# A change to a kernel

A Trainium2 kernel in Tile for eight cores. Each change is traced through the code before it is run; then its result is given, and at the end why.

## The inputs

From the reference program:

~~~python
kernel_name = 'mk_seq_preln_d1_jaxref_r4_bf00db'
~~~

The reference program's inputs, by name, type and shape, before any split over the cores:

~~~text
L0_attn_x: bfloat16 [1, 4096, 256]
L0_attn_rms_w: bfloat16 [256]
L0_attn_W_in: bfloat16 [256, 1024]
L0_attn_conv_w: bfloat16 [512, 1, 4]
L0_attn_conv_b: bfloat16 [512]
L0_attn_W_x: bfloat16 [512, 544]
L0_attn_W_dt: bfloat16 [512, 512]
L0_attn_A_log: bfloat16 [512, 16]
L0_attn_W_out: bfloat16 [512, 256]
L0_ffn_w1: bfloat16 [8, 256, 704]
L0_ffn_w3: bfloat16 [8, 256, 704]
L0_ffn_w2: bfloat16 [8, 704, 256]
~~~

## The kernel

This version passes the check below.

~~~python
import numpy as np
from contextlib import ExitStack
import concourse.tile as tile
from concourse import mybir, bass
from concourse.masks import make_identity
ALU = mybir.AluOpType
AF = mybir.ActivationFunctionType
BF = mybir.dt.bfloat16
F32 = mybir.dt.float32
G8 = [list(range(8))]
EPS = 1e-5
T = 512
H = 256
NS = 8
NCH = 8
def input_shard_spec():
    return {"L0_attn_A_log": (("core_a", "core_b"), "hbm")}
def kernel(tc, ins, outs):
    nc = tc.nc
    x_d = ins["L0_attn_x"]
    out = outs[0]
    tri = np.zeros((8, 8), np.float32)
    for r in range(8):
        tri[r, :r] = 1.0
    tri_d = nc.inline_tensor(tri, name="tri")
    with ExitStack() as st:
        const = st.enter_context(tc.tile_pool(name="const", bufs=1))
        work = st.enter_context(tc.tile_pool(name="work", bufs=2))
        dram = st.enter_context(tc.tile_pool(name="dram", bufs=1, space=bass.MemoryType.DRAM))
        ps_ = st.enter_context(tc.tile_pool(name="psum", bufs=1, space=bass.MemoryType.PSUM))
        big = st.enter_context(tc.tile_pool(name="big", bufs=2))
        sm = st.enter_context(tc.tile_pool(name="sm", bufs=2))
        def psum(tag, dtype=F32, shape=(128, T)):
            return ps_.tile(list(shape), dtype, name="ps_" + tag, tag=tag, bufs=2 if tag in ("A", "bx") else 1)
        fb = [big.tile([128, 4608], BF, name=f"fb{i}", tag="ffw", bufs=4) for i in range(4)]
        xb = big.tile([128, 2048], BF, name="xb", tag="wT")
        gb = [big.tile([128, 2048], BF, name=f"gb{i}", tag="G") for i in range(2)]
        dts = big.tile([128, 8, T], BF, name="dts", tag="ae", bufs=3)
        uTs = big.tile([128, 8, T], BF, name="uTs", tag="ae", bufs=3)
        def carve(buf, off, shape):
            v = buf[:, off:off + int(np.prod(shape))]
            pat = {1: "p a -> p a", 2: "p (a b) -> p a b", 3: "p (a b c) -> p a b c"}[len(shape)]
            return v.rearrange(pat, **dict(zip("abc"[:len(shape)], shape)))
        pid = nc.sync.partition_id()
        x_sb = carve(xb, 0, (4, 256))
        nc.sync.dma_start(out=x_sb.rearrange("i (pb par) d -> i pb (par d)", pb=2),
                          in_=x_d[0, bass.ds(pid * T, T), :].rearrange("(pb i par) d -> i pb (par d)", pb=2, par=2))
        xh_sb = carve(xb, 1024, (256,))
        nc.vector.memset(xh_sb, 0.0)
        nc.sync.dma_start(out=xh_sb[0:3, :], in_=x_d[0, bass.ds((pid + 7) % 8 * T + (T - 3), 3), :])
        def load(eng, t, src):
            eng.dma_start(out=t, in_=src)
            return t
        kp = "(k p) c -> p k c"
        wx = carve(fb[0], 0, (4, 544))
        wx_d = ins["L0_attn_W_x"][:, :].rearrange(kp, p=128)
        load(nc.scalar, wx[:, 0:2], wx_d[:, 0:2])
        alog = load(nc.scalar, const.tile([128, NS], BF, name="alog")[:], ins["L0_attn_A_log"][:, :])
        cw = load(nc.scalar, const.tile([128, 4, 4], BF, name="cw")[:], ins["L0_attn_conv_w"][:, :, :].rearrange("(b p) o k -> p b (o k)", p=128))
        load(nc.scalar, wx[:, 2:4], wx_d[:, 2:4])
        rmsw = load(nc.scalar, const.tile([128, 2], BF, name="rmsw")[:], ins["L0_attn_rms_w"][:].rearrange("(k p) -> p k", p=128))
        cb = load(nc.scalar, const.tile([128, 4], BF, name="cb")[:], ins["L0_attn_conv_b"][:].rearrange("(b p) -> p b", p=128))
        msk = const.tile([128, 8], F32, name="msk")
        nc.sync.dma_start(out=msk[:], in_=tri_d[bass.ds(pid, 1), :].rearrange("a b -> (a b)").partition_broadcast(128))
        wdt = load(nc.sync, carve(fb[0], 2176, (4, 512)), ins["L0_attn_W_dt"][:, :].rearrange(kp, p=128))
        win = load(nc.sync, carve(fb[1], 0, (2, 1024)), ins["L0_attn_W_in"][:, :].rearrange(kp, p=128))
        xF = const.tile([128, 4, 256], BF, name="xF")
        xv = x_d[0].rearrange("(m kk r t) d -> kk r t m d", m=4, kk=2, r=8)
        for kk in range(2):
            nc.sync.dma_start(out=xF[kk * 64:(kk + 1) * 64], in_=xv[kk, bass.ds(pid, 1)].rearrange("a t m d -> (a t) m d"))
        wo = load(nc.sync, const.tile([128, 4, 256], BF, name="wo")[:], ins["L0_attn_W_out"][:, :].rearrange(kp, p=128))
        ident = const.tile([128, 128], BF, name="ident")
        make_identity(nc, ident[:])
        def diag(o, src, n):
            nc.gpsimd.affine_select(o, src.unsqueeze(2).to_broadcast([128, n, 128]), [[0, n], [1, 128]],
                                    ALU.is_equal, 0.0, base=0, channel_multiplier=-1)
        ord_ = st.enter_context(ExitStack())
        ET = mybir.EngineType
        ord_.enter_context(tc.manual_schedule(engines={ET.Activation, ET.DVE, ET.PE, ET.Pool, ET.SP}))
        half = const.tile([128, 4], F32, name="half")
        nc.vector.memset(half[:], -0.5)
        zero = const.tile([128, T], BF, name="zero")
        nc.vector.memset(zero[:], 0.0)
        def keep_warm(n, tag="m"):
            ps = psum(tag)
            for _ in range(n):
                nc.tensor.matmul(ps[:], zero[:, 0:128], zero[:], start=True, stop=True)
        keep_warm(8)
        warm = const.tile([128, 1], F32, name="warm")
        nc.scalar.activation(warm[:], half[:, 0:1], AF.Exp)
        negA = const.tile([128, NS], F32, name="negA")
        nc.scalar.activation(negA[:], alog, AF.Exp)
        nc.scalar.activation(warm[:], half[:, 0:1], AF.Silu)
        def moments(mv, srcs):
            for b, src in enumerate(srcs):
                stt = work.tile([128, 6], F32, name="stt", tag="stt")
                nc.vector.bn_stats(stt[:], src)
                nc.vector.bn_aggr(mv[:, b, :], stt[:])
        def norm_scale(sc, var):
            nc.vector.tensor_scalar(sc, var, 1.0 + EPS, EPS * EPS, ALU.mult, ALU.add)
            nc.gpsimd.tensor_tensor(sc, sc, half[:, 0:sc.shape[1]], ALU.pow)
        wxT = carve(fb[2], 0, (4, T))
        Mx = carve(fb[3], 0, (4, T))
        for i in range(4):
            tp = psum("A" if i % 2 else "bx", BF)
            for k in range(4):
                nc.tensor.transpose(tp[:, k * 128:(k + 1) * 128], wx[:, k, i * 128:(i + 1) * 128], ident[:])
            nc.scalar.copy(wxT[:, i, :], tp[:])
        keep_warm(4)
        def mx(k, eng):
            ps = psum("g" if k % 2 else "o")
            for i in range(4):
                nc.tensor.matmul(ps[:], wxT[:, i, k * 128:(k + 1) * 128], wdt[:, i, :], start=(i == 0), stop=(i == 3))
            eng(Mx[:, k, :], ps[:])
        srcs = [x_sb[:, b, :] for b in range(4)] + [xh_sb]
        mv = const.tile([128, 5, 2], F32, name="mv")
        sc = const.tile([128, 5], F32, name="sc")
        moments(mv[:, 0:2], srcs[0:2])
        norm_scale(sc[:, 0:2], mv[:, 0:2, 1])
        moments(mv[:, 2:5], srcs[2:5])
        norm_scale(sc[:, 2:5], mv[:, 2:5, 1])
        xn = carve(fb[1], 2048, (5, 256))
        def xnorm(b):
            nc.vector.tensor_scalar(xn[:, b, :], srcs[b], mv[:, b, 0:1], sc[:, b:b + 1], ALU.subtract, ALU.mult)
        xnorm(0)
        xnorm(1)
        rwf = const.tile([128, 2], F32, name="rwf")
        nc.vector.tensor_copy(rwf[:], rmsw)
        cwf = const.tile([128, 4, 4], F32, name="cwf")
        nc.vector.tensor_copy(cwf[:], cw)
        cbf = const.tile([128, 4], F32, name="cbf")
        nc.vector.tensor_copy(cbf[:], cb)
        nc.vector.tensor_scalar(negA[:], negA[:], -1.0, None, ALU.mult)
        nc.vector.tensor_tensor(sc[:, 4:5], sc[:, 4:5], msk[:, 0:1], ALU.mult)
        xnorm(2)
        xnorm(3)
        xnorm(4)
        dcw = carve(fb[2], 2048, (12, 128))
        diag(dcw, cw[:, 0:3].rearrange("p b k -> p (b k)"), 12)
        mvF = const.tile([128, 4, 2], F32, name="mvF")
        scF = const.tile([128, 4], F32, name="scF")
        rsF = const.tile([128, 4], F32, name="rsF")
        diagA = const.tile([128, NS, 128], BF, name="diagA")
        diag(diagA[:], negA[:], NS)
        mx(0, nc.scalar.copy)
        mx(1, nc.scalar.copy)
        moments(mvF[:, 0:2], [xF[:, m, :] for m in range(2)])
        xnT = carve(fb[1], 3328, (2, 3 + T))
        xsp = carve(fb[3], 2048, (4, 3 + T))
        xsT = const.tile([128, 4, 2, H], BF, name="xsT")
        for k in range(2):
            tp = psum("m" if k else "y", BF, (128, T + 128))
            for b in range(5):
                nc.tensor.transpose(tp[:, b * 128:(b + 1) * 128], xn[:, b, k * 128:(k + 1) * 128], ident[:])
            o = xnT[:, k, 3:3 + T].rearrange("p (pb i par) -> p pb par i", pb=2, par=2)
            i = tp[:, 0:T].rearrange("p (pb par i) -> p pb par i", pb=2, par=2)
            if k:
                nc.scalar.mul(o, i, rwf[:, k:k + 1])
                nc.scalar.mul(xnT[:, k, 0:3], tp[:, T:T + 3], rwf[:, k:k + 1])
            else:
                nc.vector.tensor_scalar(o, i, rwf[:, k:k + 1], None, ALU.mult)
                nc.vector.tensor_scalar(xnT[:, k, 0:3], tp[:, T:T + 3], rwf[:, k:k + 1], None, ALU.mult)
        mx(2, nc.vector.tensor_copy)
        ph = psum("m", F32, (128, 4, 4))
        for c in range(4):
            for k in range(2):
                nc.tensor.matmul(ph[:, c, 0:3], win[:, k, c * 128:(c + 1) * 128], xnT[:, k, 0:3], start=(k == 0), stop=(k == 1))
        nc.vector.tensor_copy(xsp[:, :, 0:3], ph[:, :, 0:3])
        moments(mvF[:, 2:3], [xF[:, 2, :]])
        for c in (3, 0, 1, 2):
            ps = psum("bx" if c % 2 else "A")
            for k in range(2):
                nc.tensor.matmul(ps[:], win[:, k, c * 128:(c + 1) * 128], xnT[:, k, 3:3 + T], start=(k == 0), stop=(k == 1))
            if c in (3, 1):
                nc.vector.tensor_copy(xsp[:, c, 3:3 + T], ps[:])
            else:
                nc.scalar.copy(xsp[:, c, 3:3 + T], ps[:])
        mx(3, nc.scalar.copy)
        moments(mvF[:, 3:4], [xF[:, 3, :]])
        norm_scale(scF[:], mvF[:, :, 1])
        nc.vector.tensor_scalar(rsF[:], mvF[:, :, 1], EPS, None, ALU.add)
        nc.gpsimd.tensor_tensor(rsF[:], rsF[:], half[:, 0:4], ALU.pow)
        xnF = carve(gb[0], 0, (4, 256))
        xnFT = carve(gb[1], 0, (2, T))
        xln = const.tile([128, 4, 256], BF, name="xln")
        cv = carve(gb[0], 1024, (2, T))
        nc.vector.tensor_scalar(cv[:, 0, :], xsp[:, 3, 0:T], cwf[:, 3, 0:1], None, ALU.mult)
        for k in range(1, 4):
            nc.vector.tensor_scalar(cv[:, 1, :], xsp[:, 3, k:k + T], cwf[:, 3, k:k + 1], None, ALU.mult)
            nc.vector.tensor_tensor(cv[:, 0, :], cv[:, 0, :], cv[:, 1, :], ALU.add)
        def act_silu(c, src):
            nc.scalar.activation(xsT[:, c], src.rearrange("q (p two) -> q two p", two=2), AF.Silu, bias=cbf[:, c:c + 1])
        for m in range(4):
            nc.vector.tensor_scalar(xnF[:, m, :], xF[:, m, :], mvF[:, m, 0:1], scF[:, m:m + 1], ALU.subtract, ALU.mult)
        for c in range(3):
            ps = psum("A" if c % 2 else "bx")
            for k in range(4):
                nc.tensor.matmul(ps[:], dcw[:, c * 4 + k, :], xsp[:, c, k:k + T], start=(k == 0), stop=(k == 3))
            act_silu(c, ps[:])
            if c == 1:
                act_silu(3, cv[:, 0, :])
        BCs = const.tile([128, 8, 64], BF, name="BCs")
        BCr = const.tile([128, 8, 64], BF, name="BCr")
        dtr = const.tile([128, 8, 3, H], BF, name="dtr")
        uTr = const.tile([128, 8, 4, 128], BF, name="uTr")
        psb = psum("m", F32, (128, 4, 32))
        for b in range(4):
            for k in range(4):
                nc.tensor.matmul(psb[:, b, :], xsT[:, k, b % 2, b // 2 * 128:(b // 2 + 1) * 128], wx[:, k, 512:544], start=(k == 0), stop=(k == 3))
        for j in range(2):
            nc.vector.tensor_copy(BCs[:, j, :].rearrange("p (bc b n) -> p bc b n", bc=2, b=4),
                                  psb[:].rearrange("p b (bc j n) -> p j bc b n", bc=2, j=2)[:, j])
        nc.vector.tensor_copy(BCs[:, 2:8, :].rearrange("p (c j) f -> p c (j f)", c=3),
                              BCs[:, 0:2, :].rearrange("p j f -> p (j f)").unsqueeze(1).to_broadcast([128, 3, 128]))
        def dt(c):
            ps = psum("A" if c % 2 else "bx")
            for k in range(4):
                nc.tensor.matmul(ps[:], Mx[:, k, c * 128:(c + 1) * 128], xsT[:, k].rearrange("p a b -> p (a b)"), start=(k == 0), stop=(k == 3))
            nc.scalar.activation(dts[:, 2 * c, :], ps[:], AF.Softplus)
            nc.vector.tensor_copy(dts[:, 2 * c + 1, :], dts[:, 2 * c, :])
            u = us[c] = work.tile([128, 2, H], BF, name="u", tag="u")
            nc.vector.tensor_tensor(u[:].rearrange("p a b -> p (a b)"), dts[:, 2 * c, :], xsT[:, c].rearrange("p a b -> p (a b)"), ALU.mult)
        def u_t(c):
            tp = psum("y" if c % 2 else "m", BF, (128, 4, 128))
            for b in range(4):
                nc.tensor.transpose(tp[:, b, :], us[c][:, b % 2, b // 2 * 128:(b // 2 + 1) * 128], ident[:])
            nc.vector.tensor_copy(uTs[:, 2 * c, :], tp[:].rearrange("p b d -> p (b d)"))
            nc.vector.tensor_copy(uTs[:, 2 * c + 1, :], uTs[:, 2 * c, :])
        resT = const.tile([128, 4, T], BF, name="resT")
        def gate_t(k):
            tp = psum("o" if k else "g", BF)
            for m in range(4):
                nc.tensor.transpose(tp[:, m * 128:(m + 1) * 128], xnF[:, m, k * 128:(k + 1) * 128], ident[:])
            nc.vector.tensor_scalar(xnFT[:, k, :], tp[:], rwf[:, k:k + 1], None, ALU.mult)
        def gate(c):
            ps = psum("o" if c % 2 else "g")
            for k in range(2):
                nc.tensor.matmul(ps[:], win[:, k, 512 + c * 128:512 + (c + 1) * 128], xnFT[:, k, :], start=(k == 0), stop=(k == 1))
            nc.scalar.activation(resT[:, c, :], ps[:], AF.Silu)
        a2a = "R P S F -> S P R F"
        def exchange(o, i):
            with tc.collective(replica_groups=G8, shared_outs=[o], sems=1) as cc:
                inc = cc.remote_dma_broadcast_einops(o, i, remote_sem=cc.sems[0], rearrange=a2a)
                cc.wait_inc(cc.sems[0], inc, acquire=[o])
        us = {}
        exchange(BCr[:], BCs[:])
        for c in range(4):
            dt(c)
        for c in range(4):
            u_t(c)
        exchange(dtr[:, :, 0:2, :].rearrange("p s a h -> p s (a h)"), dts[:])
        exchange(uTr[:].rearrange("p s b d -> p s (b d)"), uTs[:])
        for k in range(2):
            gate_t(k)
        for c in range(4):
            gate(c)
        nc.scalar.activation(warm[:], half[:, 0:1], AF.Exp)
        Ct = const.tile([128, 2, 128], BF, name="Ct")
        ct = const.tile([128, 2, 128], BF, name="ct")
        nc.vector.tensor_copy(Ct[:].rearrange("p pb (s r) -> p pb s r", s=8),
                              BCr[:, :, 32:64].rearrange("p s (pb r) -> p pb s r", pb=2))
        tp = psum("m", BF, (128, 2, 128))
        for pb in range(2):
            nc.tensor.transpose(tp[:, pb, :], Ct[:, pb, :], ident[:])
        nc.vector.tensor_copy(ct[:], tp[:])
        scr = dram.tile([128, H], BF, name="scr")
        nc.sync.dma_start(out=scr[:], in_=ct[:].rearrange("p a b -> p (a b)"))
        BB = const.tile([128, 8, 34], BF, name="BB")
        cbe = const.tile([128, 8, 2, NS], F32, name="cbe")
        cbs = const.tile([128, 8, 2], F32, name="cbs")
        def blocks(o, par):
            return BCr[:, :, o:o + 32].rearrange("p s (pb par n) -> p s pb par n", pb=2, par=2)[:, :, :, par, :]
        nc.vector.tensor_copy(BB[:, :, 0:16].rearrange("p s (pb n) -> p s pb n", pb=2), blocks(0, 1))
        nc.vector.tensor_copy(BB[:, :, 16:32].rearrange("p s (pb n) -> p s pb n", pb=2), blocks(0, 0))
        nc.vector.tensor_tensor(cbe[:], blocks(0, 0), blocks(32, 0), ALU.mult)
        nc.vector.reduce_sum(cbs[:], cbe[:], axis=mybir.AxisListType.X)
        nc.vector.tensor_copy(BB[:, :, 32:34], cbs[:])
        cbcs, dBs, wTs, aes, Gs, bxs, hs, hps, ys_, ysns, yrs, w_, marks = ({} for _ in range(13))
        def load_c(s):
            t = cbcs[s] = big.tile([128, 2, NS, H], BF, name="cbc", tag="cbc")
            for par in range(2):
                nc.sync.dma_start(out=t[:, par].rearrange("p n t -> p (n t)"),
                                  in_=scr[s * 16 + par * 8:s * 16 + par * 8 + 8, :].rearrange("a t -> (a t)").partition_broadcast(128))
        def diag_b(s, part):
            if part == 0:
                dBs[s] = big.tile([128, 34, 128], BF, name="dB", tag="dB")
            a, b = ((0, 16), (16, 34))[part]
            diag(dBs[s][:, a:b], BB[:, s, a:b], b - a)
        load_c(0)
        load_c(1)
        diag_b(0, 0)
        diag_b(0, 1)
        for m in range(4):
            nc.vector.tensor_scalar(xln[:, m, :], xF[:, m, :], mvF[:, m, 0:1], rsF[:, m:m + 1], ALU.subtract, ALU.mult)
        def pair_dt(s):
            nc.vector.tensor_tensor(dtr[:, s, 2, :], dtr[:, s, 0, :], dtr[:, s, 1, :], ALU.add)
        def pair_cut(s):
            nc.vector.memset(dtr[:, s, 2, 0:1], 1e30)
        def odd_decay(s, g):
            if g == 0:
                wTs[s] = big.tile([128, 2, NS, 128], BF, name="wT", tag="wT")
            sl = slice(4 * g, 4 * g + 4)
            for pb in range(2):
                ps = psum("A")
                nc.tensor.matmul(ps[:], dtr[:, s, 1, pb * 128:(pb + 1) * 128], diagA[:, sl, :].rearrange("p a b -> p (a b)"), start=True, stop=True)
                nc.scalar.activation(wTs[s][:, pb, sl, :].rearrange("p a b -> p (a b)"), ps[:], AF.Exp)
        def odd_times_u(s, g):
            t = wTs[s][:, :, 4 * g:4 * g + 4, :]
            nc.vector.tensor_tensor(t, t, uTr[:, s, 0:4:2, :].unsqueeze(2).to_broadcast([128, 2, 4, 128]), ALU.mult)
        def decays(s, g):
            if g == 0:
                aes[s] = big.tile([128, 2, NS, H], BF, name="ae", tag="ae", bufs=3)
                Gs[s] = big.tile([128, NS, H], BF, name="G", tag="G")
            for n in range(4 * g, 4 * g + 4):
                nc.scalar.activation(aes[s][:, :, n, :], dtr[:, s, 0:3:2, :], AF.Exp, scale=negA[:, n:n + 1])
            sl = slice(4 * g, 4 * g + 4)
            nc.gpsimd.tensor_tensor(Gs[s][:, sl, :], aes[s][:, 0, sl, :], cbcs[s][:, 0, sl, :], ALU.mult)
        def bx(s, g):
            n0 = 2 * g
            t = bxs[s, g] = psum("bx", F32, (128, 2, H))
            for pb in range(2):
                nc.tensor.matmul(t[:, :, pb * 128:(pb + 1) * 128], uTr[:, s, pb * 2 + 1, :], dBs[s][:, pb * 8 + n0:pb * 8 + n0 + 2, :], start=(pb == 0), stop=False, skip_group_check=True)
            for pb in range(2):
                for j in range(2):
                    nc.tensor.matmul(t[:, j, pb * 128:(pb + 1) * 128], wTs[s][:, pb, n0 + j, :], dBs[s][:, 16 + pb * 8 + n0 + j, :], start=False, stop=(s == 0 and pb == 1 and j == 1), skip_group_check=True)
            if s:
                nc.tensor.matmul(t[:, :, 0], ident[:], a0h[s][:, n0:n0 + 2], start=False, stop=True, skip_group_check=True)
        a0h = {}
        a0 = const.tile([128, NCH, NS], F32, name="a0")
        dt0 = const.tile([128, NCH], F32, name="dt0")
        def first_decays():
            nc.vector.tensor_tensor(dt0[:], dtr[:, :, 0, 0], dtr[:, :, 1, 0], ALU.add)
            nc.vector.tensor_tensor(a0[:], dt0[:].unsqueeze(2).to_broadcast([128, NCH, NS]), negA[:].unsqueeze(1).to_broadcast([128, NCH, NS]), ALU.mult)
        def carry(s, gg):
            sl = slice(4 * gg, 4 * gg + 4)
            if gg == 0:
                a0h[s] = work.tile([128, NS], BF, name="a0h", tag="a0h")
            nc.vector.tensor_tensor(a0h[s][:, sl], a0[:, s, sl], hs[s - 1, gg][:, :, H - 1], ALU.mult)
        def scans(s, g):
            gg, n0 = g // 2, 2 * g
            if g % 2 == 0:
                hs[s, gg] = sm.tile([128, 4, H], BF, name="h", tag=f"h{gg}")
            h = hs[s, gg]
            k = g % 2 * 2
            marks[s, g] = nc.vector.tensor_tensor_scan(h[:, k:k + 2, :].rearrange("p n t -> p (n t)"), aes[s][:, 1, n0:n0 + 2, :].rearrange("p n t -> p (n t)"),
                                                   bxs[s, g][:].rearrange("p n t -> p (n t)"), 0.0, ALU.mult, ALU.add)
        def times_c(s, gg):
            sl = slice(4 * gg, 4 * gg + 4)
            hc = sm.tile([128, 4, H], BF, name="hc", tag="hc")
            gh = sm.tile([128, 4, H], BF, name="gh", tag="gh")
            h = hs[s, gg]
            nc.vector.tensor_tensor(hc[:], h[:], cbcs[s][:, 1, sl, :], ALU.mult)
            nc.vector.tensor_tensor(gh[:, :, 1:H], h[:, :, 0:H - 1], Gs[s][:, sl, 1:H], ALU.mult)
            if s:
                nc.vector.tensor_tensor(gh[:, :, 0], hs[s - 1, gg][:, :, H - 1], Gs[s][:, sl, 0], ALU.mult)
            else:
                nc.vector.memset(gh[:, :, 0:1], 0.0)
            hps[s, gg] = hc, gh
        def y_acc(s, gg):
            if gg == 0:
                y = ys_[s] = psum("y", F32, (128, 2, H))
                for pb in range(2):
                    nc.tensor.matmul(y[:, 0, pb * 128:(pb + 1) * 128], uTr[:, s, pb * 2, :], dBs[s][:, 32 + pb, :], start=(pb == 0), stop=False, skip_group_check=True)
            y = ys_[s]
            hc, gh = hps[s, gg]
            for par, o in ((1, hc), (0, gh)):
                for j in range(4):
                    nc.tensor.matmul(y[:, par, :], ident[:], o[:, j, :], start=False, stop=(gg == 1 and j == 3), skip_group_check=True)
        def y_out(s):
            ysns[s] = sm.tile([128, 8, 32, 2], BF, name="ysn", tag="ysn")
            nc.scalar.copy(ysns[s][:], ys_[s][:].rearrange("p par (r i) -> p r i par", r=8))
        def y_send(s):
            yr = yrs[s] = sm.tile([128, 8, 64], BF, name="yr", tag="yr", bufs=3)
            with tc.collective(replica_groups=G8, shared_outs=[yr[:]], sems=1) as cc:
                inc = cc.remote_dma_broadcast_einops(yr[:], ysns[s][:].rearrange("p r i a -> p r (i a)"), remote_sem=cc.sems[0], rearrange=a2a)
                cc.wait_inc(cc.sems[0], inc, acquire=[yr[:]])
        def load_ffn(e, after):
            t = big.tile([128, 4608], BF, name="ffw", tag="ffw", bufs=4)
            w1, w3, w2 = carve(t, 0, (2, 704)), carve(t, 1408, (2, 704)), carve(t, 2816, (6, 256))
            w_[e] = t, w2
            for o, i in ((w1, ins["L0_ffn_w1"][e].rearrange("(k p) f -> p k f", p=128)),
                         (w3, ins["L0_ffn_w3"][e].rearrange("(k p) f -> p k f", p=128)),
                         (w2[:, 0:5, :], ins["L0_ffn_w2"][e, 0:640, :].rearrange("(k p) f -> p k f", p=128)),
                         (w2[0:64, 5, :], ins["L0_ffn_w2"][e, 640:704, :])):
                d = nc.sync.dma_start(out=o, in_=i)
                tc.add_manual_dep(d.ins, after.ins.name, mybir.DependencyInfo(mybir.DependencyClass.Sync, mybir.DependencyReason.DATA), reason="behind the exchange")
        F = {"oo": psum("o", F32, (128, 2, 256))}
        def geo(u):
            m, kks = u
            return m, kks, 64 * len(kks), slice(kks[0] * 64, kks[-1] * 64 + 64)
        def ffn_in(u):
            m, kks, n, ts = geo(u)
            ys = sm.tile([128, 4, len(kks), 64], BF, name="ys", tag="ys", bufs=1)
            yz = sm.tile([128, 4, n], BF, name="yz", tag="yz", bufs=1)
            for i, kk in enumerate(kks):
                yv = yrs.pop(2 * m + kk)[:].rearrange("p (c j) t -> p j c t", j=2)
                nc.vector.tensor_tensor(ys[:, :, i, :], yv[:, 0], yv[:, 1], ALU.add)
            nc.vector.tensor_tensor(yz[:], ys[:].rearrange("p c k t -> p c (k t)"), resT[:, :, m * 128 + ts.start:m * 128 + ts.stop], ALU.mult)
            pso = F["o", u] = psum("bx", F32, (128, 256))[0:n] if m == 3 else F["oo"][:, m % 2, :]
            nc.tensor.matmul(pso, ident[:, ts], xF[:, m, :], start=True, stop=False, skip_group_check=True)
            nc.tensor.matmul(pso, ident[:, ts], xln[:, m, :], start=False, stop=False, skip_group_check=True)
            for c in range(4):
                nc.tensor.matmul(pso, yz[:, c, :], wo[:, c, :], start=False, stop=(c == 3), skip_group_check=True)
        def ffn_norm(u):
            m, kks, n, ts = geo(u)
            mv2 = F["mv", u] = work.tile([128, 1, 2], F32, name="mv2", tag="mv2")[0:n]
            rs2 = F["rs", u] = work.tile([128, 1], F32, name="rs2", tag="rs2")[0:n]
            stt = work.tile([128, 6], F32, name="stt2", tag="stt2")[0:n]
            nc.vector.bn_stats(stt, F["o", u])
            nc.vector.bn_aggr(mv2[:, 0, :], stt)
            nc.vector.tensor_scalar(rs2, mv2[:, :, 1], EPS, None, ALU.add)
            nc.gpsimd.tensor_tensor(rs2, rs2, half[0:n, 0:1], ALU.pow)
        def ffn_norm2(u):
            m, kks, n, ts = geo(u)
            nb = work.tile([128, 1], F32, name="nb", tag="nb")[0:n]
            nc.vector.tensor_scalar(nb, F["mv", u][:, 0, 0:1], F["rs", u], -1.0, ALU.mult, ALU.mult)
            xf = sm.tile([128, 256], BF, name="xf", tag="xf", bufs=1)[0:n]
            nc.scalar.activation(xf, F["o", u], AF.Identity, bias=nb, scale=F["rs", u])
            tp = psum("m", BF, (128, 2, n))
            for k in range(2):
                nc.tensor.transpose(tp[:, k, :], xf[:, k * 128:(k + 1) * 128], ident[0:n, 0:n])
            F["x", u] = sm.tile([128, 2, n], BF, name="xfT", tag="xfT", bufs=1)
            nc.scalar.copy(F["x", u][:], tp[:])
        def ffn_up(u, f0, f1, tags=("g", "m")):
            m, kks, n, ts = geo(u)
            x = F["x", u]
            gp, up = (psum(t, F32, (128, f1 - f0, n)) for t in tags)
            for i, ps in ((0, gp), (1, up)):
                for f in range(f0, f1):
                    for a, kk in enumerate(kks):
                        c = slice(a * 64, a * 64 + 64)
                        for k in range(2):
                            o = i * 1408 + k * 704 + f * 128
                            nc.tensor.matmul(ps[:, f - f0, c], w_[2 * m + kk][0][:, o:o + 128], x[:, k, c], start=(k == 0), stop=(k == 1))
            th = sm.tile([128, f1 - f0, n], F32, name="th", tag="th")
            nc.scalar.activation(th[:], gp[:], AF.Tanh, scale=0.5)
            F["u", u, f0] = gp, up, th
        def ffn_down(u, f0, f1):
            m, kks, n, ts = geo(u)
            gp, up, th = F["u", u, f0]
            sg = sm.tile([128, f1 - f0, n], BF, name="sg", tag="sg")
            hT = sm.tile([128, f1 - f0, n], BF, name="hT", tag="hT")
            nc.vector.scalar_tensor_tensor(sg[:], th[:], 1.0, gp[:], ALU.add, ALU.mult)
            nc.vector.scalar_tensor_tensor(hT[:], up[:], 0.5, sg[:], ALU.mult, ALU.mult)
            for f in range(f0, f1):
                kr = 64 if f == 5 else 128
                for a, kk in enumerate(kks):
                    c = slice(a * 64, a * 64 + 64)
                    nc.tensor.matmul(F["o", u][c, :], hT[0:kr, f - f0, c], w_[2 * m + kk][1][0:kr, f, :], start=False, stop=(f == 5), skip_group_check=True)
        def ffn_out(u):
            m, kks, n, ts = geo(u)
            osb = sm.tile([128, 256], BF, name="osb", tag="osb")[0:n]
            oall = sm.tile([128, 8, 256], BF, name="oall", tag="oall", bufs=1)[0:n]
            nc.scalar.copy(osb, F["o", u])
            with tc.collective(replica_groups=G8, shared_outs=[oall], sems=1, stream="out") as cc:
                inc = cc.remote_dma_broadcast_einops(oall, osb, remote_sem=cc.sems[0], repeat="R p f -> S p R f")
                cc.wait_inc(cc.sems[0], inc, acquire=[oall])
            for a, kk in enumerate(kks):
                t0 = (2 * m + kk) * T
                nc.sync.dma_start(out=out[0, t0:t0 + T, :].rearrange("(r t) d -> t r d", r=8), in_=oall[a * 64:(a + 1) * 64])
        pair = (0, 1)
        pair_dt(0)
        odd_decay(0, 0)
        first_decays()
        pair_cut(0)
        odd_times_u(0, 0)
        diag_b(1, 0)
        decays(0, 0)
        bx(0, 0)
        bx(0, 1)
        odd_decay(0, 1)
        pair_dt(1)
        decays(0, 1)
        nc.scalar.activation(a0[:], a0[:], AF.Exp)
        for g in range(2):
            odd_decay(1, g)
        for s in range(NCH):
            nx = s + 1 < NCH
            u_in = (s // 2 - 1, pair) if s >= 2 and s % 2 == 0 else None
            u_mid = (s // 2 - 1, pair) if s >= 3 and s % 2 == 1 else None
            if s:
                y_out(s - 1)
                y_send(s - 1)
            if s >= 4 and s % 2 == 0:
                ffn_out((s // 2 - 2, pair))
            if nx:
                diag_b(s + 1, 1)
            scans(s, 0)
            if s == 0:
                odd_times_u(0, 1)
            if nx:
                pair_cut(s + 1)
            bx(s, 2)
            if u_mid:
                ffn_norm(u_mid)
            if nx:
                decays(s + 1, 0)
            scans(s, 1)
            bx(s, 3)
            for e in {6: (5, 6), 7: (7,)}.get(s, (s - 1,) if s else ()):
                load_ffn(e, marks[s, 1])
            if nx:
                odd_times_u(s + 1, 0)
            if u_mid:
                ffn_norm2(u_mid)
            times_c(s, 0)
            if u_mid:
                ffn_up(u_mid, 0, 3)
            y_acc(s, 0)
            if nx:
                carry(s + 1, 0)
                decays(s + 1, 1)
            scans(s, 2)
            if nx:
                odd_times_u(s + 1, 1)
                if u_mid:
                    ffn_down(u_mid, 0, 3)
                    ffn_up(u_mid, 3, 6)
            elif u_mid:
                ffn_up(u_mid, 3, 6, ("A", "A"))
            scans(s, 3)
            if nx:
                bx(s + 1, 0)
                bx(s + 1, 1)
            if s + 2 < NCH:
                odd_decay(s + 2, 0)
                odd_decay(s + 2, 1)
            times_c(s, 1)
            y_acc(s, 1)
            if nx:
                carry(s + 1, 1)
            if s + 2 < NCH:
                load_c(s + 2)
                diag_b(s + 2, 0)
                pair_dt(s + 2)
            if u_mid and nx:
                ffn_down(u_mid, 3, 6)
            if u_in:
                ffn_in(u_in)
        y_out(7)
        y_send(7)
        u2, ua, ub = (2, pair), (3, (0,)), (3, (1,))
        ffn_in(ua)
        ffn_norm(ua)
        ffn_down(u2, 0, 3)
        ffn_down(u2, 3, 6)
        ffn_out(u2)
        ffn_norm2(ua)
        ffn_up(ua, 0, 6)
        ffn_in(ub)
        ffn_norm(ub)
        ffn_down(ua, 0, 6)
        ffn_norm2(ub)
        ffn_out(ua)
        ffn_up(ub, 0, 6)
        ffn_down(ub, 0, 6)
        ffn_out(ub)
        ord_.close()
~~~

## The check

Each version is built for the chip and then run in the instruction-level simulator with its race detector on. The run must end, and the outputs must be finite and agree with the reference within bounds. A version can fail by a data race, a semaphore race, a deadlock, NaN or inf, wrong values, a read of memory that it has not written, or a refusal by the build. The simulator fills memory that was never written with NaN and refuses most reads of bytes that still belong to an earlier tile. Tile gives a tile its slot at its first write; tiles of one tag take their slots in the order in which the code first writes them, while other ready work may be reordered; a deadlock over slots is found when the kernel is built. The race detector takes semaphore waits and drains, with what follows from them, as order. Queue order serves between TensorE's matmuls and transposes, except in the row-tile case below; on another engine it does not order a compute instruction's write after an earlier compute instruction's read, whatever the distance. It also counts as data races, when nothing orders them, two engines on one PSUM bank and 32-partition quadrant, reads included; two matmuls from different row tiles of one tiling mode into one bank and quadrant; and two Pool instructions in which different Q7 cores both read or both write the same 16 partitions, the cores being counted from each operand's start partition. A wait on an engine's compute instruction covers its earlier compute instructions. Most reads of SBUF or PSUM bytes last written under another tensor's name are refused, padding included.

## Change 1, to the kernel above

~~~diff
--- before.py
+++ after.py
@@ -14,7 +14,7 @@
 NS = 8
 NCH = 8
 def input_shard_spec():
-    return {"L0_attn_A_log": (("core_a", "core_b"), "hbm")}
+    return {"L0_attn_A_log": (("core_a", "core_b"), "hbm"), "L0_attn_W_dt": (None, ("core_a", "core_b"))}
 def kernel(tc, ins, outs):
     nc = tc.nc
     x_d = ins["L0_attn_x"]
@@ -58,12 +58,12 @@
         alog = load(nc.scalar, const.tile([128, NS], BF, name="alog")[:], ins["L0_attn_A_log"][:, :])
         cw = load(nc.scalar, const.tile([128, 4, 4], BF, name="cw")[:], ins["L0_attn_conv_w"][:, :, :].rearrange("(b p) o k -> p b (o k)", p=128))
         load(nc.scalar, wx[:, 2:4], wx_d[:, 2:4])
-        rmsw = load(nc.scalar, const.tile([128, 2], BF, name="rmsw")[:], ins["L0_attn_rms_w"][:].rearrange("(k p) -> p k", p=128))
-        cb = load(nc.scalar, const.tile([128, 4], BF, name="cb")[:], ins["L0_attn_conv_b"][:].rearrange("(b p) -> p b", p=128))
         msk = const.tile([128, 8], F32, name="msk")
         nc.sync.dma_start(out=msk[:], in_=tri_d[bass.ds(pid, 1), :].rearrange("a b -> (a b)").partition_broadcast(128))
-        wdt = load(nc.sync, carve(fb[0], 2176, (4, 512)), ins["L0_attn_W_dt"][:, :].rearrange(kp, p=128))
+        rmsw = load(nc.sync, const.tile([128, 2], BF, name="rmsw")[:], ins["L0_attn_rms_w"][:].rearrange("(k p) -> p k", p=128))
+        wdt = load(nc.sync, carve(fb[0], 2176, (4, 128)), ins["L0_attn_W_dt"][:, :].rearrange(kp, p=128))
         win = load(nc.sync, carve(fb[1], 0, (2, 1024)), ins["L0_attn_W_in"][:, :].rearrange(kp, p=128))
+        cb = load(nc.sync, const.tile([128, 4], BF, name="cb")[:], ins["L0_attn_conv_b"][:].rearrange("(b p) -> p b", p=128))
         xF = const.tile([128, 4, 256], BF, name="xF")
         xv = x_d[0].rearrange("(m kk r t) d -> kk r t m d", m=4, kk=2, r=8)
         for kk in range(2):
@@ -100,18 +100,22 @@
             nc.vector.tensor_scalar(sc, var, 1.0 + EPS, EPS * EPS, ALU.mult, ALU.add)
             nc.gpsimd.tensor_tensor(sc, sc, half[:, 0:sc.shape[1]], ALU.pow)
         wxT = carve(fb[2], 0, (4, T))
-        Mx = carve(fb[3], 0, (4, T))
+        Mxs = carve(fb[0], 2688, (4, 128))
+        Mx = carve(fb[3], 0, (8, 512))
         for i in range(4):
             tp = psum("A" if i % 2 else "bx", BF)
             for k in range(4):
                 nc.tensor.transpose(tp[:, k * 128:(k + 1) * 128], wx[:, k, i * 128:(i + 1) * 128], ident[:])
             nc.scalar.copy(wxT[:, i, :], tp[:])
-        keep_warm(4)
-        def mx(k, eng):
-            ps = psum("g" if k % 2 else "o")
+        ps = psum("g", F32, (128, 4, 128))
+        for k in range(4):
             for i in range(4):
-                nc.tensor.matmul(ps[:], wxT[:, i, k * 128:(k + 1) * 128], wdt[:, i, :], start=(i == 0), stop=(i == 3))
-            eng(Mx[:, k, :], ps[:])
+                nc.tensor.matmul(ps[:, k, :], wxT[:, i, k * 128:(k + 1) * 128], wdt[:, i, :], start=(i == 0), stop=(i == 3))
+        nc.scalar.copy(Mxs, ps[:])
+        with tc.collective(replica_groups=G8, shared_outs=[Mx], sems=1) as cc:
+            inc = cc.remote_dma_broadcast_einops(Mx, Mxs.rearrange("p k c -> p (k c)"), remote_sem=cc.sems[0], repeat="R p f -> S p R f")
+            cc.wait_inc(cc.sems[0], inc, acquire=[Mx])
+        Mxv = Mx.rearrange("p r (k c) -> p r k c", k=4)
         srcs = [x_sb[:, b, :] for b in range(4)] + [xh_sb]
         mv = const.tile([128, 5, 2], F32, name="mv")
         sc = const.tile([128, 5], F32, name="sc")
@@ -135,18 +139,16 @@
         xnorm(2)
         xnorm(3)
         xnorm(4)
-        dcw = carve(fb[2], 2048, (12, 128))
+        dcw = carve(fb[2], 2064, (12, 128))
         diag(dcw, cw[:, 0:3].rearrange("p b k -> p (b k)"), 12)
         mvF = const.tile([128, 4, 2], F32, name="mvF")
         scF = const.tile([128, 4], F32, name="scF")
         rsF = const.tile([128, 4], F32, name="rsF")
         diagA = const.tile([128, NS, 128], BF, name="diagA")
         diag(diagA[:], negA[:], NS)
-        mx(0, nc.scalar.copy)
-        mx(1, nc.scalar.copy)
         moments(mvF[:, 0:2], [xF[:, m, :] for m in range(2)])
         xnT = carve(fb[1], 3328, (2, 3 + T))
-        xsp = carve(fb[3], 2048, (4, 3 + T))
+        xsp = carve(fb[2], 0, (4, 3 + T))
         xsT = const.tile([128, 4, 2, H], BF, name="xsT")
         for k in range(2):
             tp = psum("m" if k else "y", BF, (128, T + 128))
@@ -160,7 +162,6 @@
             else:
                 nc.vector.tensor_scalar(o, i, rwf[:, k:k + 1], None, ALU.mult)
                 nc.vector.tensor_scalar(xnT[:, k, 0:3], tp[:, T:T + 3], rwf[:, k:k + 1], None, ALU.mult)
-        mx(2, nc.vector.tensor_copy)
         ph = psum("m", F32, (128, 4, 4))
         for c in range(4):
             for k in range(2):
@@ -171,15 +172,10 @@
             ps = psum("bx" if c % 2 else "A")
             for k in range(2):
                 nc.tensor.matmul(ps[:], win[:, k, c * 128:(c + 1) * 128], xnT[:, k, 3:3 + T], start=(k == 0), stop=(k == 1))
-            if c in (3, 1):
+            if c == 3:
                 nc.vector.tensor_copy(xsp[:, c, 3:3 + T], ps[:])
             else:
                 nc.scalar.copy(xsp[:, c, 3:3 + T], ps[:])
-        mx(3, nc.scalar.copy)
-        moments(mvF[:, 3:4], [xF[:, 3, :]])
-        norm_scale(scF[:], mvF[:, :, 1])
-        nc.vector.tensor_scalar(rsF[:], mvF[:, :, 1], EPS, None, ALU.add)
-        nc.gpsimd.tensor_tensor(rsF[:], rsF[:], half[:, 0:4], ALU.pow)
         xnF = carve(gb[0], 0, (4, 256))
         xnFT = carve(gb[1], 0, (2, T))
         xln = const.tile([128, 4, 256], BF, name="xln")
@@ -188,10 +184,12 @@
         for k in range(1, 4):
             nc.vector.tensor_scalar(cv[:, 1, :], xsp[:, 3, k:k + T], cwf[:, 3, k:k + 1], None, ALU.mult)
             nc.vector.tensor_tensor(cv[:, 0, :], cv[:, 0, :], cv[:, 1, :], ALU.add)
+        moments(mvF[:, 3:4], [xF[:, 3, :]])
+        norm_scale(scF[:], mvF[:, :, 1])
+        nc.vector.tensor_scalar(rsF[:], mvF[:, :, 1], EPS, None, ALU.add)
+        nc.gpsimd.tensor_tensor(rsF[:], rsF[:], half[:, 0:4], ALU.pow)
         def act_silu(c, src):
             nc.scalar.activation(xsT[:, c], src.rearrange("q (p two) -> q two p", two=2), AF.Silu, bias=cbf[:, c:c + 1])
-        for m in range(4):
-            nc.vector.tensor_scalar(xnF[:, m, :], xF[:, m, :], mvF[:, m, 0:1], scF[:, m:m + 1], ALU.subtract, ALU.mult)
         for c in range(3):
             ps = psum("A" if c % 2 else "bx")
             for k in range(4):
@@ -215,17 +213,17 @@
         def dt(c):
             ps = psum("A" if c % 2 else "bx")
             for k in range(4):
-                nc.tensor.matmul(ps[:], Mx[:, k, c * 128:(c + 1) * 128], xsT[:, k].rearrange("p a b -> p (a b)"), start=(k == 0), stop=(k == 3))
+                nc.tensor.matmul(ps[:], Mxv[:, 2 * c, k, :], xsT[:, k].rearrange("p a b -> p (a b)"), start=(k == 0), stop=(k == 3))
             nc.scalar.activation(dts[:, 2 * c, :], ps[:], AF.Softplus)
             nc.vector.tensor_copy(dts[:, 2 * c + 1, :], dts[:, 2 * c, :])
-            u = us[c] = work.tile([128, 2, H], BF, name="u", tag="u")
-            nc.vector.tensor_tensor(u[:].rearrange("p a b -> p (a b)"), dts[:, 2 * c, :], xsT[:, c].rearrange("p a b -> p (a b)"), ALU.mult)
+            u = us[c] = carve(gb[1], 1024 + c % 2 * T, (2, H)) if c > 1 else work.tile([128, 2, H], BF, name="u", tag="u")[:]
+            nc.vector.tensor_tensor(u.rearrange("p a b -> p (a b)"), dts[:, 2 * c, :], xsT[:, c].rearrange("p a b -> p (a b)"), ALU.mult)
         def u_t(c):
             tp = psum("y" if c % 2 else "m", BF, (128, 4, 128))
             for b in range(4):
                 nc.tensor.transpose(tp[:, b, :], us[c][:, b % 2, b // 2 * 128:(b // 2 + 1) * 128], ident[:])
             nc.vector.tensor_copy(uTs[:, 2 * c, :], tp[:].rearrange("p b d -> p (b d)"))
-            nc.vector.tensor_copy(uTs[:, 2 * c + 1, :], uTs[:, 2 * c, :])
+            nc.gpsimd.tensor_copy(uTs[:, 2 * c + 1, :], uTs[:, 2 * c, :])
         resT = const.tile([128, 4, T], BF, name="resT")
         def gate_t(k):
             tp = psum("o" if k else "g", BF)
@@ -233,7 +231,7 @@
                 nc.tensor.transpose(tp[:, m * 128:(m + 1) * 128], xnF[:, m, k * 128:(k + 1) * 128], ident[:])
             nc.vector.tensor_scalar(xnFT[:, k, :], tp[:], rwf[:, k:k + 1], None, ALU.mult)
         def gate(c):
-            ps = psum("o" if c % 2 else "g")
+            ps = psum("A" if c % 2 else "bx")
             for k in range(2):
                 nc.tensor.matmul(ps[:], win[:, k, 512 + c * 128:512 + (c + 1) * 128], xnFT[:, k, :], start=(k == 0), stop=(k == 1))
             nc.scalar.activation(resT[:, c, :], ps[:], AF.Silu)
@@ -244,27 +242,36 @@
                 cc.wait_inc(cc.sems[0], inc, acquire=[o])
         us = {}
         exchange(BCr[:], BCs[:])
-        for c in range(4):
-            dt(c)
-        for c in range(4):
-            u_t(c)
-        exchange(dtr[:, :, 0:2, :].rearrange("p s a h -> p s (a h)"), dts[:])
-        exchange(uTr[:].rearrange("p s b d -> p s (b d)"), uTs[:])
-        for k in range(2):
-            gate_t(k)
-        for c in range(4):
-            gate(c)
-        nc.scalar.activation(warm[:], half[:, 0:1], AF.Exp)
+        dt(0)
+        for m in range(4):
+            nc.vector.tensor_scalar(xnF[:, m, :], xF[:, m, :], mvF[:, m, 0:1], scF[:, m:m + 1], ALU.subtract, ALU.mult)
+        dt(1)
+        dt(2)
+        dt(3)
         Ct = const.tile([128, 2, 128], BF, name="Ct")
         ct = const.tile([128, 2, 128], BF, name="ct")
         nc.vector.tensor_copy(Ct[:].rearrange("p pb (s r) -> p pb s r", s=8),
                               BCr[:, :, 32:64].rearrange("p s (pb r) -> p pb s r", pb=2))
-        tp = psum("m", BF, (128, 2, 128))
+        tp = psum("A", BF, (128, 2, 128))
         for pb in range(2):
             nc.tensor.transpose(tp[:, pb, :], Ct[:, pb, :], ident[:])
+        for k in range(2):
+            gate_t(k)
+        dtr_in = dtr[:, :, 0:2, :].rearrange("p s a h -> p s (a h)")
+        uTr_in = uTr[:].rearrange("p s b d -> p s (b d)")
+        with tc.collective(replica_groups=G8, shared_outs=[dtr_in, uTr_in], sems=2) as cc:
+            inc = cc.remote_dma_broadcast_einops(dtr_in, dts[:], remote_sem=cc.sems[0], rearrange=a2a)
+            for c in range(4):
+                u_t(c)
+            inc2 = cc.remote_dma_broadcast_einops(uTr_in, uTs[:], remote_sem=cc.sems[1], rearrange=a2a)
+            cc.wait_inc(cc.sems[0], inc, acquire=[dtr_in])
+            cc.wait_inc(cc.sems[1], inc2, acquire=[uTr_in])
         nc.vector.tensor_copy(ct[:], tp[:])
         scr = dram.tile([128, H], BF, name="scr")
         nc.sync.dma_start(out=scr[:], in_=ct[:].rearrange("p a b -> p (a b)"))
+        for c in range(4):
+            gate(c)
+        nc.scalar.activation(warm[:], half[:, 0:1], AF.Exp)
         BB = const.tile([128, 8, 34], BF, name="BB")
         cbe = const.tile([128, 8, 2, NS], F32, name="cbe")
         cbs = const.tile([128, 8, 2], F32, name="cbs")
@@ -491,20 +498,19 @@
             if nx:
                 pair_cut(s + 1)
             bx(s, 2)
+            if nx:
+                decays(s + 1, 0)
+            scans(s, 1)
             if u_mid:
                 ffn_norm(u_mid)
-            if nx:
-                decays(s + 1, 0)
-            scans(s, 1)
             bx(s, 3)
             for e in {6: (5, 6), 7: (7,)}.get(s, (s - 1,) if s else ()):
                 load_ffn(e, marks[s, 1])
             if nx:
                 odd_times_u(s + 1, 0)
+            times_c(s, 0)
             if u_mid:
                 ffn_norm2(u_mid)
-            times_c(s, 0)
-            if u_mid:
                 ffn_up(u_mid, 0, 3)
             y_acc(s, 0)
             if nx:
~~~

### Trace

1. The diff, hunk by hunk.
 - `input_shard_spec`: `L0_attn_W_dt` is sharded on its second axis over `core_a`, `core_b`.
 - Loads: `rmsw` and `cb` move to `nc.sync`; `wdt` shrinks to `(4, 128)` at `fb[0]` 2176..2688.
 - `Mx` becomes `(8, 512)` in `fb[3]` 0..4096; new `Mxs` at `fb[0]` 2688..3200; `mx` is replaced by one PSUM tile "g" and a collective; `keep_warm(4)` goes.
 - `dcw` moves to `fb[2]` 2064..3600; `xsp` moves to `fb[2]` 0..2060.
 - Copy of c=1 goes to ScalarE; moments of m=3 and `rsF` come later; `xnF` is written after `dt(0)`.
 - `dt` reads `Mxv[:, 2*c, k, :]`; `u` for c>1 lives in `gb[1]` 1024..2048; the second `uTs` copy runs on Pool.
 - `gate` uses tags A/bx; `Ct`, its transposes and `gate_t` move up; the two exchanges become one collective with two semaphores.
 - Main loop: `ffn_norm` goes after `scans(s, 1)`; `times_c(s, 0)` precedes `ffn_norm2`.

2. Sharding. The old `A_log` spec is `(("core_a","core_b"), "hbm")`, loaded as `[128, NS]` with NS=8, so the full tensor is [512, 16]: axis 0 over 4 (core_a, core_b), axis 1 over 2 (hbm). `W_dt` is [512, 512]; its second axis over 4 gives [512, 128], which matches the `(4, 128)` view. Which core holds which quarter? `dts[:, 2*c]` and `2*c+1` are sent to ranks 2c and 2c+1, so rank r works on channel block r//2, and `alog` for that block comes from the (core_a, core_b) index. So (core_a, core_b) index = r//2 and hbm = r%2. Gathered `Mx[:, r, :]` holds rank r's quarter r//2, and `Mxv[:, 2*c]` is rank 2c's, block c. This closes.

3. The product. Old: `Mx[:, k, c*128..]` = sum over i of wxT[:, i, k-block]^T wdt[:, i, c-block]. New: `ps[:, k, :]` with the local 128 columns, copied to `Mxs` [128,4,128]. Sent flat as 512 values; `Mx` is `(8, 512)`, then `"p r (k c) -> p r k c", k=4`. `Mxv[:, 2*c, k, :]` is [128,128], the same lhsT. In PSUM four groups share one bank, each opened by `start=(i == 0)`. Groups are sequential, k outer and i inner, so a later clear of bits leaves a finished group's data. 4×128 fp32 is 2 KiB, one bank. Right values.

4. The collective. `repeat="R p f -> S p R f"` is the form that `ffn_out` uses: out `oall` [n, 8, 256], in `osb` [n, 256]. Here out is [128,8,512] and in is [128,512]; shapes correspond. `Mx` is a carved view of `fb[3]`, as `shared_outs`; `yr[:]` and `oall` (a slice) are tile views too. Is the remote write into `fb[3]` safe against an earlier reader on a peer? In this version nothing precedes it in `fb[3]`: its first write is this collective. All eight cores allocate it at the same address, being the same program. Tag "ffw" has four buffers; first-write order of fb[0..3]: the code writes `wx` (fb[0]), `win` (fb[1]), `wxT` (fb[2]), then `Mx`. Four slots, four tiles, so no wait.

   Whether a peer may send before this core has its slot ready rests on the collective's ready signals, whose builder lines are not printed. `load_ffn` later takes fb slots only after their last reads; slot reuse is tracked by releases. Nothing changes in kind.

5. `fb[0]` layout: `wx` 4×544=2176, `wdt` 512 to 2688, `Mxs` to 3200, under 4608. `Mxs` reads by the DMA must end before `load_ffn` overwrites fb[0]. The collective's send reads the tile and is traced as an access; also `load_ffn` waits on `marks[s, 1]`, far later. Closed by Tile's release, which depends on all accessors.

6. `fb[2]`: `wxT` holds 0..2048; `xsp` 0..2060 overwrites it. First `xsp` write is `nc.vector.tensor_copy(xsp[:, :, 0:3], ph...)`. Readers of `wxT` are the Mx matmuls on TensorE, earlier in program order; Tile adds the WAR wait on the same tile. `dcw` 2064..3600 does not overlap 2060. `dcw` was at 2048, now 2064 leaves room for xsp. `xsp` reads in conv: c<3 through k:k+T up to 515, written 0:3 and 3:515 for every c in (3,0,1,2). Full. `xsp` rows have 515 elements, 2-byte alignment legal, as before.

7. `xnF` order. `cv` is `gb[0]` 1024..2048, `xnF` 0..1024: disjoint. `xnF` written after `dt(0)`, read by `gate_t` later: after. `scF` comes from `norm_scale(scF[:], mvF[:, :, 1])` after moments of m=3: m=0,1 / 2 / 3 all written before. `rsF` is used by `xln` after. Fine.
   First writes of tag "G": `gb[0]` is first written by `cv`, `gb[1]` now first by `u` of c=2 (1024 + 0) in `dt(2)`, before `xnFT`. Order gb[0], gb[1] kept. Later `Gs[0]` takes gb[0]'s slot after its readers, `Gs[1]` takes gb[1]'s after `u_t(3)` and the gates: all precede in program order.

8. `u` in `gb[1]`: c=2 at 1024..1536, c=3 at 1024+512=1536..2048; `xnFT` is 0..1024. Disjoint. `us[c][:, b%2, ...]` indexes [128,2,256] APs in both cases. Work tag "u" has two buffers for c=0,1, so all four dt can precede u_t without a slot wait. Formerly four tiles of two buffers, with dt(2) before u_t(0): under manual schedule that would need u_t(0) later on the queues. In the old code VectorE's dt(2) write would wait for u_t(0) transposes on PE behind dt(2), dt(3) matmuls; dt(3) matmul needs only ps, so it passed. The new code removes the wait.

9. PSUM tags. Banks: A×2, bx×2, g, o, m, y = 8. `F["oo"]` takes "o" after `gate_t(1)`; `mx` and `gate` no longer use "o". New `ps` "g" follows `keep_warm` on "m". `gate_t(0)` uses "g", `gate_t(1)` "o".
   `tp` for Ct now on "A", first written after dt(3) (A) and read by `tensor_copy(ct[:], tp[:])` after the u_t block. Between, A is used by nobody else; then `gate(1)` and `gate(3)` take A. A's slots: dt(1) a0, dt(3) a1 or whichever, tp, gate(1), gate(3). gate(3) waits on `ct` copy, on VectorE before it in order; no cycle.
   Name clash: `tp` inside `gate_t` and `u_t` is a function local, so the outer `tp` survives. `ps` at kernel level likewise.

10. Order on queues under manual schedule. VectorE: `Ct` copy waits for `BCr`, which needs exchange 1; all ranks send `BCs` before. PE: Ct transposes wait for it, then gate_t, u_t. The first wait does not depend on anything after it on any rank, since exchange 1's send comes before. Exchange Mx is waited for by dt(0); its send follows wx and wdt, with no exchange before it. No cycle.
   Where do waits of the Mx collective sit: `cc.wait_inc(...)` is written before later Pool/ACT work; it waits only for peers' Mx sends, each free of later work.

11. Joint collective. Two semaphores; `inc` waits on sems[0], `inc2` on sems[1], each with its own acquire. Compute `u_t` is traced between sends inside the block. Is that allowed? The block is a context with normal instructions; what the builder does on exit is not printed. Two semaphores mean neither count meets the other's increments. `dtr_in` covers `[:, :, 0:2, :]` of row 3, rearranged (a h) contiguous 512; used before in the same form. `dtr[:, s, 2]` is written by pair_dt later.

12. Pool copy `nc.gpsimd.tensor_copy(uTs[:, 2*c+1, :], uTs[:, 2*c, :])`: SBUF both sides, legal; PSUM untouched. It waits for VectorE's copy. Pool neighbours: consecutive copies each read 16 partitions per core at start partition 0, same cores, so no cross-core clash. If the sends run on Pool, they stand in order: the dts send precedes, the uTs send follows and needs the Pool copies by semaphore.

13. First `uTs`/`dts` slots in "ae" (bufs 3): `dts` by dt(0), `uTs` by u_t(0), `aes[0]` third, `aes[1]` takes dts's slot after its send. Unchanged.

14. `rwf` reads `rmsw` loaded on sync; `cbf` reads `cb` behind `win`. Delay only; `cb` first used on VectorE. `wdt` DMA has 256-byte rows: contiguous last dim, legal.

15. Main loop. `ffn_norm(u_mid)` moves past `decays(s+1,0)` and `scans(s,1)`. It reads `F["o",u]` on bank "o", written by `ffn_in` one trip earlier. Pool order: `decays`' Gs product now precedes the pow of `rs2`. `ffn_norm2` on ACT needs rs2; on ACT the decays exps come before. `times_c(s,0)` on VectorE needs `cbcs`, `Gs`, `hs`: all earlier. For s=7 nx false: ffn_norm, norm2, up still run. `if u_mid:` merges norm2 and up; the same guard. At s=3: `ffn_norm` nb after times_c; hc/gh two buffers, freed by earlier y_acc. bx(s,3) waits on scans(s,1) to free a bx slot, earlier in order. No cycle. One bank, "o": `ffn_out` of the other half reads earlier; Tile serialises a tile's banks.

16. Weighing. No line found wrong: slots, offsets and ranks agree. Riskiest new access is the remote write of `Mx` into `fb[3]` read by `dt`, closed by `cc.wait_inc(cc.sems[0], inc, acquire=[Mx])`; the quarter order is closed by `Mxv[:, 2 * c, k, :]` together with the `A_log` spec. What remains is the unseen behaviour of compute inside a collective block. The forecast is that it passes.

Verdict before the run: it passes the check (chance of passing: 77 in 100).

### Result

The version passed the check.

## Why change 1 passed

A near version deadlocked:

~~~text
concourse.bass_interp.DeadlockException: Deadlock detected!
Tile ps_m_430 (needed by I-431, InstMatmult from kernel.py::224) is waiting for a slot of tag 'm' of pool 'psum' (bufs=1); all of that tag's slots are held by ps_m_412.
If the tiles on a line above must be live at the same time, raise bufs= for their tag or give some of them another tag.
Core 0, ins I-432, InstMatmult from kernel.py::224 deadlocked waiting for instruction I-431, InstMatmult from kernel.py::224 to start in instruction I-432
Core 0, ins I-433, InstMatmult from kernel.py::224 deadlocked waiting for instruction I-432, InstMatmult from kernel.py::224 to start in instruction I-433
[cut]
~~~

From that version to this one:

~~~diff
--- before.py
+++ after.py
@@ -253,5 +253,5 @@
         nc.vector.tensor_copy(Ct[:].rearrange("p pb (s r) -> p pb s r", s=8),
                               BCr[:, :, 32:64].rearrange("p s (pb r) -> p pb s r", pb=2))
-        tp = psum("m", BF, (128, 2, 128))
+        tp = psum("A", BF, (128, 2, 128))
         for pb in range(2):
             nc.tensor.transpose(tp[:, pb, :], Ct[:, pb, :], ident[:])
~~~

The weak place is `tp`, the PSUM tile of the `Ct` transposes. The change writes it before the `u_t` calls but reads it with `nc.vector.tensor_copy(ct[:], tp[:])` after them, under `manual_schedule`, which keeps the written order on TensorE and VectorE.

`u_t(0)` takes `psum("m", ...)`, and tag "m" has one buffer. With `tp` on "m", `u_t(0)`'s transposes wait for `tp` to be released by the `ct` copy. That copy stands on VectorE behind the `uTs` copies, which wait for those transposes. The near version's message fits: `ps_m_430`, needed by I-431, finds the only slot held by `ps_m_412`. Line 224, counted from the hunk headers, is the transpose in `u_t`, so the waiting tile is `u_t(0)`'s; the "m" tile written last before it and not yet read is `tp`.

`tp = psum("A", BF, (128, 2, 128))` removes the cycle. Tag "A" has two buffers, and nothing else takes it between `dt(3)` and the `ct` copy: `gate_t` uses "g" and "o", `u_t` "m" and "y". `gate(1)` takes `dt(3)`'s slot, and `gate(3)` waits for `tp`'s slot behind a copy already written. In the passing kernel before the change `tp` was on "m" safely, since it came after all `u_t` calls and `ct` was copied at once.

The rule, slots of a tag passing in written order, comes from the check's text; the message shows the one slot held.

On a chip. No chip run of this version is shown, and a pass in the simulator leaves that open.

The trace in hindsight. The forecast was right. Step 9 decided it: it listed the users of "A" after `dt(3)` and found the `ct` copy, on VectorE, written before `gate(3)`, whose matmuls run on TensorE. It did not spell out that "m" would have closed a cycle with `u_t(0)`. Step 10 says of `cc.wait_inc(...)` "it waits only for peers' Mx sends"; it executes nothing, and later accesses to `Mx` on this core wait. Step 15 says "`ffn_norm` nb after `times_c`"; `nb` is made in `ffn_norm2`. Neither changes the result. Steps 4, 11 and 12 leaned on unprinted builder behaviour (ready signals, compute inside a collective block, where sends run); the pass shows these did not fail in the simulator.

To carry over. When a PSUM tile's write is moved ahead of other users under a manual schedule but its evacuation stays behind them, check that no instruction between the two needs the same tag's last free slot.
